# A change to a kernel

A Trainium2 kernel in Tile for eight cores. Each change is traced through the code before it is run; then its result is given, and at the end why.

## The reference

~~~python
import numpy as np
import jax
import jax.numpy as jnp
def _softmax(x, axis=-1):
    return jax.nn.softmax(x, axis=axis)
def _gelu(x):
    return jax.nn.gelu(x, approximate=True)
def _silu(x):
    return jax.nn.silu(x)
def _sigmoid(x):
    return jax.nn.sigmoid(x)
def _layernorm(x, axis=-1, eps=1e-05):
    m = jnp.mean(x, axis=axis, keepdims=True)
    v = jnp.var(x, axis=axis, keepdims=True)
    return (x - m) / jnp.sqrt(v + eps)
def _scatter_add(tgt, idx, src, axis=0):
    return tgt.at[idx].add(src)
def _segment_sum(src, seg, n):
    return jax.ops.segment_sum(src, seg, n)
kernel_name = 'mk_seq_postln_d1_jaxref_r8_422bff'
def setup_float32(seed: int=0):
    np.random.seed(seed)
    _w = jnp.asarray
    def _L0_attn_setup():
        import jax, jax.numpy as jnp
        import numpy as np
        B, T, C, R = (8, 128, 128, 64)
        EPS = 1e-05
        key = jax.random.key(0)
        ks = jax.random.split(key, 8)
        x = jax.random.normal(ks[0], (B, T, C), dtype=jnp.float32)
        W_attn = jax.random.normal(ks[1], (3 * C, C), dtype=jnp.float32) * 0.02
        W_proj = jax.random.normal(ks[2], (C, C), dtype=jnp.float32) * 0.02
        lora_attn_A = jax.random.normal(ks[3], (C, R), dtype=jnp.float32) * 0.02
        lora_attn_B = jax.random.normal(ks[4], (R, 3 * C), dtype=jnp.float32) * 0.02
        lora_proj_A = jax.random.normal(ks[5], (C, R), dtype=jnp.float32) * 0.02
        lora_proj_B = jax.random.normal(ks[6], (R, C), dtype=jnp.float32) * 0.02
        bn_gamma = jnp.ones((3 * C,), dtype=jnp.float32)
        bn_beta = jnp.zeros((3 * C,), dtype=jnp.float32)
        return {'x': x, 'W_attn': W_attn, 'W_proj': W_proj, 'lora_attn_A': lora_attn_A, 'lora_attn_B': lora_attn_B, 'lora_proj_A': lora_proj_A, 'lora_proj_B': lora_proj_B, 'bn_gamma': bn_gamma, 'bn_beta': bn_beta}
    _L0_attn_in = _L0_attn_setup()
    def _L0_ffn_setup():
        import jax, jax.numpy as jnp
        import numpy as np
        B, L, D = (4, 256, 128)
        E, K, S = (8, 2, 2)
        F = 176
        SCALE = 1.0
        INIT = 0.02
        def _swiglu(x, wg, wu, wd):
            return jax.nn.silu(x @ wg) * (x @ wu) @ wd
        key = jax.random.key(0)
        ks = jax.random.split(key, 8)
        return {'hidden_states': jax.random.normal(ks[0], (B, L, D), jnp.float32), 'gate_w': jax.random.normal(ks[1], (D, E), jnp.float32) * INIT, 'exp_gate': jax.random.normal(ks[2], (E, D, F), jnp.float32) * INIT, 'exp_up': jax.random.normal(ks[3], (E, D, F), jnp.float32) * INIT, 'exp_down': jax.random.normal(ks[4], (E, F, D), jnp.float32) * INIT, 'sh_gate': jax.random.normal(ks[5], (S, D, F), jnp.float32) * INIT, 'sh_up': jax.random.normal(ks[6], (S, D, F), jnp.float32) * INIT, 'sh_down': jax.random.normal(ks[7], (S, F, D), jnp.float32) * INIT}
    _L0_ffn_in = _L0_ffn_setup()
    _d = {'L0_attn_x': _L0_attn_in['x'], 'L0_attn_W_attn': _L0_attn_in['W_attn'], 'L0_attn_W_proj': _L0_attn_in['W_proj'], 'L0_attn_lora_attn_A': _L0_attn_in['lora_attn_A'], 'L0_attn_lora_attn_B': _L0_attn_in['lora_attn_B'], 'L0_attn_lora_proj_A': _L0_attn_in['lora_proj_A'], 'L0_attn_lora_proj_B': _L0_attn_in['lora_proj_B'], 'L0_attn_bn_gamma': _L0_attn_in['bn_gamma'], 'L0_attn_bn_beta': _L0_attn_in['bn_beta'], 'L0_ffn_gate_w': _L0_ffn_in['gate_w'], 'L0_ffn_exp_gate': _L0_ffn_in['exp_gate'], 'L0_ffn_exp_up': _L0_ffn_in['exp_up'], 'L0_ffn_exp_down': _L0_ffn_in['exp_down'], 'L0_ffn_sh_gate': _L0_ffn_in['sh_gate'], 'L0_ffn_sh_up': _L0_ffn_in['sh_up'], 'L0_ffn_sh_down': _L0_ffn_in['sh_down']}
    _x0 = _d['L0_attn_x']
    _d['L0_attn_x'] = jax.random.normal(jax.random.fold_in(jax.random.key(0), 1), (4, 512, 128), dtype=_x0.dtype)
    del _x0
    return _d
def reference_float32(L0_attn_x, L0_attn_W_attn, L0_attn_W_proj, L0_attn_lora_attn_A, L0_attn_lora_attn_B, L0_attn_lora_proj_A, L0_attn_lora_proj_B, L0_attn_bn_gamma, L0_attn_bn_beta, L0_ffn_gate_w, L0_ffn_exp_gate, L0_ffn_exp_up, L0_ffn_exp_down, L0_ffn_sh_gate, L0_ffn_sh_up, L0_ffn_sh_down):
    def _L0_attn_ref(x, W_attn, W_proj, lora_attn_A, lora_attn_B, lora_proj_A, lora_proj_B, bn_gamma, bn_beta):
        import jax, jax.numpy as jnp
        import numpy as np
        B, T, C, R = (8, 128, 128, 64)
        EPS = 1e-05
        Bb, Tt, Cc = x.shape
        Wm_attn = W_attn + (lora_attn_A @ lora_attn_B).reshape(W_attn.shape)
        xa = jnp.einsum('btc,dc->btd', x, Wm_attn)
        mean = xa.mean(axis=(0, 1))
        var = xa.var(axis=(0, 1))
        xa = (xa - mean) * jax.lax.rsqrt(var + EPS) * bn_gamma + bn_beta
        q, k, v = jnp.split(xa, 3, axis=-1)
        scale = 1.0 / jnp.sqrt(jnp.asarray(Cc, dtype=x.dtype))
        att = jnp.einsum('btc,bsc->bts', q, k) * scale
        causal = jnp.tril(jnp.ones((Tt, Tt), dtype=bool))
        att = jnp.where(causal[None, :, :], att, -jnp.inf)
        att = jax.nn.softmax(att, axis=-1)
        y = jnp.einsum('bts,bsc->btc', att, v)
        y = jnp.einsum('btc,dc->btd', y, W_proj)
        Wm_proj = W_proj + (lora_proj_A @ lora_proj_B).reshape(W_proj.shape)
        y = jnp.einsum('btc,dc->btd', y, Wm_proj)
        return y
    def _L0_ffn_ref(hidden_states, gate_w, exp_gate, exp_up, exp_down, sh_gate, sh_up, sh_down):
        import jax, jax.numpy as jnp
        import numpy as np
        B, L, D = (4, 256, 128)
        E, K, S = (8, 2, 2)
        F = 176
        SCALE = 1.0
        INIT = 0.02
        def _swiglu(x, wg, wu, wd):
            return jax.nn.silu(x @ wg) * (x @ wu) @ wd
        Bx, Lx, Dx = hidden_states.shape
        x = hidden_states.reshape(-1, Dx)
        T = x.shape[0]
        shared = jnp.zeros_like(x)
        for i in range(sh_gate.shape[0]):
            shared = shared + _swiglu(x, sh_gate[i], sh_up[i], sh_down[i])
        logits = x @ gate_w
        probs = jax.nn.softmax(logits.astype(jnp.float32), axis=-1)
        w, sel = jax.lax.top_k(probs, K)
        w = w / jnp.sum(w, axis=-1, keepdims=True)
        w = w.astype(hidden_states.dtype)
        Wte = jnp.zeros((T, exp_gate.shape[0]), hidden_states.dtype)
        Wte = Wte.at[jnp.arange(T)[:, None], sel].add(w)
        routed = jnp.zeros_like(x)
        for e in range(exp_gate.shape[0]):
            routed = routed + Wte[:, e:e + 1] * _swiglu(x, exp_gate[e], exp_up[e], exp_down[e])
        out = shared + SCALE * routed
        return out.reshape(Bx, Lx, Dx)
    x = L0_attn_x
    x = _layernorm(x + _L0_attn_ref(x, L0_attn_W_attn, L0_attn_W_proj, L0_attn_lora_attn_A, L0_attn_lora_attn_B, L0_attn_lora_proj_A, L0_attn_lora_proj_B, L0_attn_bn_gamma, L0_attn_bn_beta), axis=-1)
    x = _layernorm(x + _L0_ffn_ref(x, L0_ffn_gate_w, L0_ffn_exp_gate, L0_ffn_exp_up, L0_ffn_exp_down, L0_ffn_sh_gate, L0_ffn_sh_up, L0_ffn_sh_down), axis=-1)
    return x
_drawn_inputs = setup_float32
def setup_float32(seed=0):
    import zlib
    import numpy as np
    out = dict(_drawn_inputs(seed))
    spreads = {'L0_attn_bn_gamma': (1.0, 0.6), 'L0_attn_bn_beta': (0.0, 0.8)}
    factors = {'L0_attn_W_attn': 5.357,
     'L0_attn_W_proj': 4.666,
     'L0_attn_lora_attn_A': 8.0,
     'L0_attn_lora_attn_B': 8.0,
     'L0_attn_lora_proj_A': 8.0,
     'L0_attn_lora_proj_B': 8.0,
     'L0_ffn_gate_w': 8.0,
     'L0_ffn_exp_gate': 8.0,
     'L0_ffn_exp_up': 8.0,
     'L0_ffn_exp_down': 8.0,
     'L0_ffn_sh_gate': 5.932,
     'L0_ffn_sh_up': 5.907,
     'L0_ffn_sh_down': 5.878}
    for name, (base, spread) in spreads.items():
        noise = np.random.default_rng([zlib.crc32(name.encode()), seed]).standard_normal(out[name].shape)
        drawn = base * np.exp(spread * noise) if base else spread * noise
        out[name] = jnp.asarray(drawn.astype(out[name].dtype))
    for name, factor in factors.items():
        out[name] = (out[name] * factor).astype(out[name].dtype)
    return out
def setup_inputs():
    return {k: jnp.asarray(v).astype(jnp.bfloat16) for k, v in setup_float32(0).items()}
def reference(**inputs):
    out = reference_float32(**{k: v.astype(jnp.float32) for k, v in inputs.items()})
    return jax.tree.map(lambda v: v.astype(jnp.bfloat16), out)
~~~

## The kernel

This version passes the check below.

~~~python
from contextlib import ExitStack
import ml_dtypes
import numpy as np
import concourse.bass as bass
from concourse import mybir
from concourse.libnrt import (
    PhysicalAddress,
    get_dma_mask_from_physical,
    logical_to_physical_core_id,
)
F32 = mybir.dt.float32
F32R = mybir.dt.float32r
BF16 = mybir.dt.bfloat16
ALU = mybir.AluOpType
ACTF = mybir.ActivationFunctionType
AX = mybir.AxisListType
POOL = mybir.EngineType.Pool
NEG = -1.0e30
EPS = 1e-5
def input_shard_spec():
    return {}
def kernel(tc, ins, outs):
    nc = tc.nc
    P = 128
    N_TOK = 2048
    E = P + 8
    x = ins["L0_attn_x"]
    out = outs[0]
    sc = 1.0 / float(np.sqrt(128.0))
    tri = np.arange(P)
    strict = np.where(tri[None, :] < tri[:, None], 0.0, NEG)
    incl = np.where(tri[None, :] <= tri[:, None], 0.0, NEG)
    mask_tab = nc.inline_tensor(np.stack([strict, incl]).astype(ml_dtypes.bfloat16), name="mask_tab")
    with ExitStack() as ctx:
        cp = ctx.enter_context(tc.tile_pool(name="const", bufs=1))
        wk = ctx.enter_context(tc.tile_pool(name="work", bufs=2))
        ps = ctx.enter_context(tc.tile_pool(name="ps", bufs=8, space=bass.MemoryType.PSUM))
        ctx.enter_context(tc.manual_schedule())
        def psum(shape, dtype=F32):
            return ps.tile(shape, dtype, tag="ps", name="ps")
        def sb(shape, dtype, name):
            return cp.tile(shape, dtype, name=name)
        mm = nc.tensor.matmul
        xs = sb([P, 8, 258], BF16, "xs")
        nc.vector.memset(xs[:, :, 0:1], 1.0)
        nc.vector.memset(xs[:, :, 257:258], 1.0)
        dummy = sb([P, 2], F32, "dummy")
        nc.vector.memset(dummy[:], 0.0)
        nc.scalar.activation(dummy[:, 0:1], dummy[:, 0:1], ACTF.Exp)
        warm = sb([P, 512], BF16, "warm")
        nc.vector.memset(warm[:], 0.0)
        A1 = sb([P, 64], BF16, "A1")
        B1 = sb([64, 384], BF16, "B1")
        W3 = sb([P, 3, P], BF16, "W3")
        xv = x[:, :, :].flatten().rearrange("(p n c) -> p n c", p=P, n=8)
        nc.gpsimd.dma_start(out=B1[:], in_=ins["L0_attn_lora_attn_B"][:, :])
        nc.sync.dma_start(out=A1[:], in_=ins["L0_attn_lora_attn_A"][:, :])
        nc.sync.dma_start(out=W3[:], in_=ins["L0_attn_W_attn"][:, :].rearrange("(i t) c -> i t c", t=3))
        for m in range(0, 8, 2):
            nc.sync.dma_start(out=xs[:, m:m + 2, 1:257], in_=xv[:, m:m + 2, :])
        pid_a = nc.scalar.partition_id()
        bq = pid_a // 2
        hq = pid_a % 2
        xk = sb([P, 2, 2, P], BF16, "xk")
        xb = x[:, :, :].rearrange("b (h p j) c -> b h p j c", h=2, j=2)
        own = xb[bass.ds(bq, 1), :, :, bass.ds(hq, 1), :].rearrange("b h p j c -> p (b h j) c")
        oth = xb[bass.ds(bq, 1), :, :, bass.ds(1 - hq, 1), :].rearrange("b h p j c -> p (b h j) c")
        hold = sb([P, 1], BF16, "hold")
        nc.scalar.copy(hold[:], A1[:, 0:1])
        nc.scalar.dma_start(out=xk[:, :, 0, :], in_=own)
        nc.scalar.dma_start(out=xk[:, :, 1, :], in_=oth)
        mask = sb([P, 4, P], BF16, "mask")
        nc.scalar.dma_start(
            out=mask[:, 3, :], in_=mask_tab[bass.ds(hq, 1), :, :].rearrange("o p s -> p (o s)")
        )
        ident = sb([P, P], BF16, "ident")
        nc.gpsimd.memset(ident[:], 1.0)
        nc.gpsimd.affine_select(
            out=ident[:], in_=ident[:], compare_op=ALU.is_equal, fill=0.0, base=0, pattern=[[-1, P]],
            channel_multiplier=1,
        )
        A2 = sb([P, 64], BF16, "A2")
        B2 = sb([64, P], BF16, "B2")
        Wp = sb([P, P], BF16, "Wp")
        gbr = sb([6, P], BF16, "gbr")
        gw = sb([P, 8], BF16, "gw")
        nc.sync.dma_start(out=gbr[0:3, :], in_=ins["L0_attn_bn_gamma"][:].rearrange("(b j) -> b j", j=P))
        nc.sync.dma_start(out=gbr[3:6, :], in_=ins["L0_attn_bn_beta"][:].rearrange("(b j) -> b j", j=P))
        nc.gpsimd.dma_start(out=gw[:], in_=ins["L0_ffn_gate_w"][:, :])
        nc.gpsimd.dma_start(out=A2[:], in_=ins["L0_attn_lora_proj_A"][:, :])
        nc.gpsimd.dma_start(out=B2[:], in_=ins["L0_attn_lora_proj_B"][:, :])
        nc.gpsimd.dma_start(out=Wp[:], in_=ins["L0_attn_W_proj"][:, :])
        wg = sb([P, 1408 + 384], BF16, "wg")
        wu = sb([P, 1408 + 384], BF16, "wu")
        wd = sb([P, 14, P], BF16, "wd")
        pid_s = nc.sync.partition_id()
        mhalf = sb([P, 2], F32, "mhalf")
        nc.vector.memset(mhalf[:], -0.5)
        epst = sb([P, 1], F32, "epst")
        nc.vector.memset(epst[:], EPS)
        identf = sb([P, P], F32, "identf")
        nc.vector.memset(mask[:, 0:3, :], 0.0)
        nc.vector.memset(wg[:, 1760:1792], 0.0)
        nc.vector.memset(wu[:, 1760:1792], 0.0)
        nc.vector.memset(wd[96:128, 13, :], 0.0)
        nc.vector.tensor_copy(identf[:], ident[:])
        identr = sb([P, P], F32R, "identr")
        nc.vector.tensor_copy(identr[:], ident[:])
        cent = sb([P, E], BF16, "cent")
        nc.vector.tensor_scalar(cent[:, 0:P], ident[:], -1.0 / P, None, ALU.add)
        nc.gpsimd.affine_select(
            out=mask[:, 2, :], in_=mask[:, 2, :], compare_op=ALU.is_ge, fill=NEG, base=0, pattern=[[-1, P]],
            channel_multiplier=1,
        )
        warm_ps = psum([P, 512])
        def keep_warm(n, cols=512):
            for _ in range(n):
                mm(warm_ps[:, 0:cols], lhsT=warm[:, 0:P], rhs=warm[:, 0:cols], start=True, stop=True)
        keep_warm(3)
        keep_warm(1, 256)
        near = [sb([P, 3, 2, P], BF16, f"near{h}") for h in range(2)]
        far = [sb([P, 2, P], BF16, f"far{h}") for h in range(2)]
        cc = ctx.enter_context(
            tc.collective(
                replica_groups=[list(range(8))], shared_outs=[t[:] for t in near + far], sems=4
            )
        )
        m2_ps = psum([P, 130])
        mm(m2_ps[:], lhsT=warm[:, 0:P], rhs=warm[:, 0:130], start=True, stop=False)
        at_ps = psum([64, P], BF16)
        nc.tensor.transpose(at_ps[:], A1[:], ident[:])
        AT = sb([64, P], BF16, "AT")
        nc.vector.tensor_copy(AT[:], at_ps[:])
        wt_ps = psum([P, 384])
        wt3 = wt_ps[:].rearrange("c (i t) -> c t i", t=3)
        for s in range(3):
            mm(wt3[:, s, :], lhsT=W3[:, s, :], rhs=ident[:], start=(s == 0), stop=False)
        for s in range(3):
            mm(wt3[:, s, :], lhsT=B1[:, s * P:(s + 1) * P], rhs=AT[:], start=False, stop=(s == 2))
        WT = sb([P, 384], F32, "WT")
        nc.vector.tensor_copy(WT[:], wt_ps[:])
        WTh = sb([P, 256], BF16, "WTh")
        nc.scalar.copy(WTh[:], WT[:, 0:256])
        WTl = sb([P, 256], BF16, "WTl")
        nc.vector.tensor_sub(WTl[:], WT[:, 0:256], WTh[:])
        gb_ps = psum([P, 6], BF16)
        gb = sb([P, 2, 3], F32, "gb")
        cst = sb([P, 2], F32, "cst")
        gks = sb([P, 1], F32, "gks")
        for m in range(8):
            mm(m2_ps[:, 0:129], lhsT=xs[:, m, 1:129], rhs=xs[:, m, 0:129], start=False, stop=False)
            mm(m2_ps[:, 1:130], lhsT=xs[:, m, 129:257], rhs=xs[:, m, 129:258], start=False, stop=(m == 7))
        m2 = sb([P, 129], F32, "m2")
        nc.vector.tensor_scalar(m2[:, 1:129], m2_ps[:, 1:129], 1.0 / N_TOK, None, ALU.mult)
        nc.vector.tensor_scalar(
            m2[:, 0:1], m2_ps[:, 0:1], m2_ps[:, 129:130], 1.0 / N_TOK, ALU.add, ALU.mult
        )
        wm_ps = psum([P, 3, P])
        for b in range(3):
            nc.tensor.transpose(wm_ps[:, b, :], WT[:, b * P:(b + 1) * P], identf[:])
        cg_ps = psum([P, 8])
        mm(cg_ps[:], lhsT=cent[:, 0:P], rhs=gw[:], start=True, stop=True)
        Wqk = sb([P, 2, 129], F32, "Wqk")
        nc.scalar.copy(Wqk[:, :, 1:129], wm_ps[:, 0:2, :])
        Wv = sb([P, 129], F32, "Wv")
        Wm = [Wqk[:, 0, :], Wqk[:, 1, :], Wv[:]]
        nmean = [w[:, 0:1] for w in Wm]
        xt_ps = psum([P, 4, P], BF16)
        for h in range(2):
            for o in range(2):
                nc.tensor.transpose(xt_ps[:, 2 * h + o, :], xk[:, h, o, :], ident[:])
        cg = sb([P, 8], F32, "cg")
        A2f = sb([P, 64], F32, "A2f")
        nc.gpsimd.tensor_copy(A2f[:], A2[:])
        nc.vector.tensor_copy(cg[:], cg_ps[:])
        st_ps = [psum([P, 129]) for _ in range(3)]
        for b in range(2):
            mm(st_ps[b][:], lhsT=WT[:, b * P:(b + 1) * P], rhs=m2[:], start=True, stop=True)
        nc.tensor.transpose(gb_ps[:], gbr[:], ident[0:6, 0:6])
        a2_ps = psum([64, E])
        mm(a2_ps[:, 0:P], lhsT=A2[:], rhs=cent[:, 0:P], start=True, stop=True)
        mm(a2_ps[:, P:E], lhsT=A2f[:], rhs=cg[:], start=True, stop=True)
        mm(st_ps[2][:], lhsT=WT[:, 2 * P:3 * P], rhs=m2[:], start=True, stop=True)
        xkT = sb([P, 2, 2, P], BF16, "xkT")
        nc.scalar.copy(xkT[:].rearrange("c h o p -> c (h o) p"), xt_ps[:])
        nc.scalar.copy(Wv[:, 1:129], wm_ps[:, 2, :])
        A2T = sb([64, E], F32, "A2T")
        B2f = sb([64, P], F32, "B2f")
        pace = sb([P, 1], BF16, "pace")
        nc.scalar.copy(A2T[:], a2_ps[:])
        nc.gpsimd.tensor_copy(pace[:], xk[:, 1, 1, 0:1])
        Wpf = sb([P, P], F32, "Wpf")
        nc.gpsimd.tensor_copy(Wpf[:], Wp[:])
        nc.gpsimd.tensor_copy(B2f[:], B2[:])
        nc.gpsimd.tensor_copy(wg[:, 1408:1409], pace[:])
        cgh = cent[:, P:E]
        cgl = sb([P, 8], BF16, "cgl")
        nc.gpsimd.tensor_copy(cgh, cg[:])
        nc.gpsimd.tensor_sub(cgl[:], cg[:], cgh)
        for w, shn in ((wg, "L0_ffn_sh_gate"), (wu, "L0_ffn_sh_up")):
            nc.sync.dma_start(
                out=w[:, 1408:1760].rearrange("c (s f) -> c s f", s=2),
                in_=ins[shn][:, :, :].rearrange("s c f -> c s f"),
            )
        for w, exn in ((wg, "L0_ffn_exp_gate"), (wu, "L0_ffn_exp_up")):
            nc.sync.dma_start(
                out=w[:, 0:1408].rearrange("c (e f) -> c e f", e=8),
                in_=ins[exn][:, :, :].rearrange("e c f -> c e f"),
            )
        shd = ins["L0_ffn_sh_down"][:, :, :].rearrange("s f d -> (s f) d")
        nc.sync.dma_start(out=wd[:, 11:13, :], in_=shd[0:256, :].rearrange("(k p) d -> p k d", p=P))
        nc.sync.dma_start(out=wd[0:96, 13, :], in_=shd[256:352, :])
        nc.sync.dma_start(
            out=wd[:, 0:11, :],
            in_=ins["L0_ffn_exp_down"][:, :, :].flatten().rearrange("(p k d) -> p k d", p=P, k=11),
        )
        q_ps = psum([P, 2, P])
        mm(q_ps[:], lhsT=WTh[:, 0:P], rhs=xkT[:, :, 0, :], start=True, stop=False)
        mm(q_ps[:], lhsT=WTl[:, 0:P], rhs=xkT[:, :, 0, :], start=False, stop=True)
        k_ps = [psum([P, 2, P]) for _ in range(2)]
        def keys(h):
            mm(k_ps[h][:], lhsT=WTh[:, P:2 * P], rhs=xkT[:, h, :, :], start=True, stop=False)
            mm(k_ps[h][:], lhsT=WTl[:, P:2 * P], rhs=xkT[:, h, :, :], start=False, stop=True)
        keys(0)
        wpt_ps = psum([P, E])
        mm(wpt_ps[:], lhsT=B2f[:], rhs=A2T[:], start=True, stop=False)
        mm(wpt_ps[:, 0:P], lhsT=Wp[:], rhs=cent[:, 0:P], start=False, stop=False)
        mm(wpt_ps[:, P:E], lhsT=Wpf[:], rhs=cg[:], start=False, stop=True)
        keys(1)
        ve3 = sb([P, 3], F32, "ve3")
        var = sb([P, 3], F32, "var")
        rst = sb([P, 3], F32, "rst")
        junk = [sb([P, 129], F32, f"junk{b}") for b in range(3)]
        def variance(b):
            nc.vector.tensor_tensor_reduce(
                out=junk[b][:], in0=st_ps[b][:], in1=Wm[b], scale=1.0, scalar=EPS, op0=ALU.mult,
                op1=ALU.add, accum_out=ve3[:, b:b + 1],
            )
        def first(b):
            nc.vector.tensor_scalar(nmean[b], st_ps[b][:, 0:1], -1.0, None, ALU.mult)
        def rstd(lo, hi):
            nc.gpsimd.tensor_tensor(rst[:, lo:hi], var[:, lo:hi], mhalf[:, 0:hi - lo], ALU.pow)
        first(0)
        variance(0)
        first(1)
        nc.vector.tensor_copy(gb[:].rearrange("p a b -> p (a b)"), gb_ps[:])
        variance(1)
        nc.vector.tensor_scalar(var[:, 0:2], ve3[:, 0:2], EPS, None, ALU.max)
        rstd(0, 2)
        first(2)
        variance(2)
        nc.vector.tensor_scalar(gks[:], gb[:, 0, 1:2], sc, None, ALU.mult)
        nc.vector.tensor_scalar(var[:, 2:3], ve3[:, 2:3], EPS, None, ALU.max)
        rstd(2, 3)
        nc.vector.tensor_mul(cst[:, 0:1], gks[:], gb[:, 0, 0:1])
        nc.vector.tensor_mul(cst[:, 1:2], gks[:], gb[:, 1, 0:1])
        c10 = sb([P, 2], F32, "c10")
        qc = sb([P, 2, P], F32, "qc")
        nc.scalar.activation(qc[:], q_ps[:], ACTF.Identity, bias=nmean[0], scale=1.0)
        WpT = sb([P, E], F32, "WpT")
        kT = sb([P, 2, 2 * P], F32, "kT")
        nc.scalar.copy(kT[:, 0, :], k_ps[0][:].rearrange("c o p -> c (o p)"))
        nc.scalar.copy(WpT[:], wpt_ps[:])
        nc.scalar.copy(kT[:, 1, :], k_ps[1][:].rearrange("c o p -> c (o p)"))
        s0_ps = psum([P, 2, P])
        s1_ps = psum([P, 4, P])
        mm(s0_ps[:], lhsT=ident[:], rhs=mask[:, 2:4, :], start=True, stop=False)
        mm(s1_ps[:], lhsT=ident[:], rhs=mask[:], start=True, stop=False)
        nc.vector.scalar_tensor_tensor(
            out=c10[:, 0:1], in0=rst[:, 0:1], scalar=rst[:, 1:2], in1=cst[:, 0:1], op0=ALU.mult, op1=ALU.mult
        )
        nc.vector.tensor_mul(c10[:, 1:2], rst[:, 1:2], cst[:, 1:2])
        qs = [sb([P, P], F32, "qs0"), sb([P, P], F32, "qs1")]
        nc.vector.tensor_scalar(qs[0][:], qc[:, 0, :], c10[:, 0:1], c10[:, 1:2], ALU.mult, ALU.add)
        nc.scalar.activation(qs[1][:], qc[:, 1, :], ACTF.Identity, bias=c10[:, 1:2], scale=c10[:, 0:1])
        MT = sb([P, E], F32, "MT")
        mt_ps = psum([P, E])
        mm(mt_ps[:], lhsT=Wpf[:], rhs=WpT[:], start=True, stop=True)
        av = sb([P, 2], F32, "av")
        nc.vector.tensor_mul(av[:, 0:1], rst[:, 2:3], gb[:, 0, 2:3])
        aMT = sb([P, E], F32, "aMT")
        bbc = sb([P, P], F32, "bbc")
        nc.vector.tensor_scalar(aMT[:], mt_ps[:], av[:, 0:1], None, ALU.mult)
        nc.scalar.copy(MT[:], mt_ps[:])
        nc.vector.scalar_tensor_tensor(
            out=av[:, 1:2], in0=nmean[2], scalar=av[:, 0:1], in1=gb[:, 1, 2:3], op0=ALU.mult, op1=ALU.add
        )
        mm(s0_ps[:], lhsT=qs[0][:], rhs=kT[:, 0, :], start=False, stop=True)
        g_ps = psum([P, E])
        mm(g_ps[:], lhsT=Wv[:, 1:129], rhs=aMT[:], start=True, stop=True)
        mm(s1_ps[:], lhsT=qs[1][:], rhs=kT[:], start=False, stop=True)
        Gh = sb([P, E], BF16, "Gh")
        Gl = sb([P, E], BF16, "Gl")
        xG = sb([P, 4, E], F32, "xG")
        xres = sb([P, 2, E], F32, "xres")
        nmax = [sb([P, 1], F32, f"nmax{h}") for h in range(2)]
        p_sb = [sb([P, 2 * h + 2, P], F32R, f"p{h}") for h in range(2)]
        lsum = [sb([P, 1], F32, f"lsum{h}") for h in range(2)]
        rl = [sb([P, 1], F32, f"rl{h}") for h in range(2)]
        pT = [sb([P, 2, P], F32, "pT0"), sb([P, 4, P], F32, "pT1")]
        z1 = [sb([P, E], F32, "z10"), sb([P, E], F32, "z11")]
        def flat(t):
            return t[:].rearrange("t a s -> t (a s)")
        def peak(h, s_ps):
            nc.vector.reduce_max(nmax[h][:], flat(s_ps), axis=AX.X, negate=True)
        def soften(h, s_ps):
            nc.scalar.activation(
                p_sb[h][:], s_ps[:], ACTF.Exp, bias=nmax[h][:], scale=1.0, accum_out=lsum[h][:]
            )
        def flip(h, i, copy):
            for a in range(2):
                nc.tensor.transpose(pt_ps[h + i][:, a, :], p_sb[h][:, 2 * i + a, :], identr[:])
            copy(pT[h][:, 2 * i:2 * i + 2, :], pt_ps[h + i][:])
        def mix(h, o_ps, blocks):
            for a in blocks:
                mm(o_ps[:], lhsT=pT[h][:, a, :], rhs=xG[:, a, :], start=(a == 0), stop=(a == 2 * h + 1))
        def residual(h, o_ps):
            nc.vector.scalar_tensor_tensor(
                out=z1[h][:], in0=o_ps[:], scalar=rl[h][:], in1=xres[:, h, :], op0=ALU.mult, op1=ALU.add
            )
        peak(0, s0_ps)
        nc.vector.tensor_copy(bbc[:], av[:, 1:2].to_broadcast([P, P]))
        nc.scalar.copy(Gh[:], g_ps[:])
        soften(0, s0_ps)
        nc.vector.tensor_sub(Gl[:], g_ps[:], Gh[:])
        peak(1, s1_ps)
        pt_ps = [psum([P, 2, P], F32R) for _ in range(3)]
        flip(0, 0, nc.scalar.copy)
        xg_ps = [psum([P, 2, E]) for _ in range(2)]
        for i in range(2):
            for o in range(2):
                for part, g in enumerate((Gh, Gl)):
                    mm(xg_ps[i][:, o, :], lhsT=xkT[:, i, o, :], rhs=g[:], start=(part == 0), stop=(part == 1))
        nc.scalar.copy(xG[:, 0:2, :], xg_ps[0][:])
        nc.vector.tensor_copy(xG[:, 2:4, :], xg_ps[1][:])
        r_ps = [psum([P, E]), None]
        def centred(h):
            mm(r_ps[h][:], lhsT=xkT[:, h, 0, :], rhs=cent[:], start=True, stop=False)
            mm(r_ps[h][:, P:E], lhsT=xkT[:, h, 0, :], rhs=cgl[:], start=False, stop=False)
            mm(r_ps[h][:], lhsT=bbc[:], rhs=MT[:], start=False, stop=True)
        centred(0)
        soften(1, s1_ps)
        o0_ps = psum([P, E])
        mix(0, o0_ps, range(2))
        nc.vector.reciprocal(rl[0][:], lsum[0][:])
        nc.vector.tensor_copy(xres[:, 0, :], r_ps[0][:])
        residual(0, o0_ps)
        flip(1, 0, nc.scalar.copy)
        x1 = [sb([P, P], F32, f"x1{h}") for h in range(2)]
        x1T = [sb([P, P], BF16, f"x1T{h}") for h in range(2)]
        nm = [sb([P, 1], F32, f"nm{h}") for h in range(2)]
        sq = [sb([P, P], F32, f"sq{h}") for h in range(2)]
        ve = [sb([P, 1], F32, f"ve{h}") for h in range(2)]
        rs = [sb([P, 1], F32, f"rs{h}") for h in range(2)]
        m8 = [sb([P, 8], F32, f"m8{h}") for h in range(2)]
        nmr = [sb([P, 1], F32, f"nmr{h}") for h in range(2)]
        th = [sb([P, 8], F32, f"th{h}") for h in range(2)]
        sel = [sb([P, 8], F32, f"sel{h}") for h in range(2)]
        wx = [sb([P, 8, 16], BF16, f"wx{h}") for h in range(2)]
        def power(h):
            nc.vector.tensor_tensor_reduce(
                out=sq[h][:], in0=z1[h][:, 0:P], in1=z1[h][:, 0:P], scale=1.0 / P, scalar=EPS, op0=ALU.mult,
                op1=ALU.add, accum_out=ve[h][:],
            )
        def rsqrt(h):
            nc.gpsimd.tensor_tensor(rs[h][:], ve[h][:], mhalf[:, 0:1], ALU.pow)
        def turn(src):
            t_ps = psum([P, P])
            nc.tensor.transpose(t_ps[:], src[:], identf[:])
            return t_ps
        def normal(h):
            nc.vector.tensor_scalar(x1[h][:], z1[h][:, 0:P], rs[h][:], None, ALU.mult)
        groups = [(11, 3), (0, 4), (4, 3), (7, 3), (10, 1)]
        def project(w, h, gi):
            c0, n = groups[gi]
            dst = psum([P, n, P])
            for k in range(n):
                ch = c0 + k
                if ch < 11:
                    lhsT = w[:, 0:1408].rearrange("c (p k) -> c k p", k=11)[:, ch, :]
                else:
                    lhsT = w[:, 1408 + (ch - 11) * P:1408 + (ch - 10) * P]
                mm(dst[:, k, :], lhsT=lhsT, rhs=x1T[h][:], start=True, stop=True)
            return dst
        def act(h, gi, g_ps):
            n = groups[gi][1]
            sg = wk.tile([P, 4, P], BF16, name="sg", bufs=8)
            nc.scalar.activation(sg[:, 0:n, :], g_ps[:], ACTF.Silu)
            return sg
        def weigh(eng, h, gi, sg, wb):
            c0, n = groups[gi]
            if c0 == 11:
                return sg
            sw = wk.tile([P, 4, P], BF16, name="sw", bufs=8)
            eng.tensor_mul(sw[:, 0:n, :], sg[:, 0:n, :], wb[:].unsqueeze(1).to_broadcast([P, n, P]))
            return sw
        def lift(h, gi, u_ps):
            c0, n = groups[gi]
            us = wk.tile([P, 4, P], BF16, name="us", bufs=8)
            nc.scalar.copy(us[:, 0:n, :], u_ps[:])
            return us
        def gated(h, gi, sw, u):
            n = groups[gi][1]
            hh = wk.tile([P, 4, P], BF16, name="hh", bufs=8)
            nc.vector.tensor_mul(hh[:, 0:n, :], sw[:, 0:n, :], u[:, 0:n, :])
            return hh
        def down(h, gi, hh, y_ps, last):
            c0, n = groups[gi]
            for k in range(n):
                mm(
                    y_ps, lhsT=hh[:, k, :], rhs=wd[:, c0 + k, :], start=False,
                    stop=(last and k == n - 1),
                )
        def send():
            for arm in tc.SwitchCoreId([POOL], n=128):
                r = arm.logical % 8
                base = arm.logical - r
                dst_phys = logical_to_physical_core_id(base, arm.node_id_4)
                if r:
                    pa = PhysicalAddress.from_phys(dst_phys, node_id=arm.node_id_4)
                    for h in range(2):
                        slot = far[h][:, r - 6, :] if r >= 6 else near[h][:, r // 2, r % 2, :]
                        cc.remote_dma(
                            slot, near[h][:, 0, 0, :], remote_sem=cc.sems[2 * h + (r >= 6)],
                            pid=pa.pnc, routing_id=pa.rid,
                            dma_engine_mask=get_dma_mask_from_physical(arm.pa.phys, dst_phys),
                        )
                else:
                    cc.wait_entry_barrier(synchronizes=[])
                    def lanes(ranks):
                        return sum(
                            get_dma_mask_from_physical(
                                logical_to_physical_core_id(base + rr, arm.node_id_4), dst_phys
                            ).bit_count()
                            for rr in ranks
                        )
                    for h in range(2):
                        cc.wait_inc(cc.sems[2 * h], lanes(range(1, 6)), acquire=[near[h][:]])
                        cc.wait_inc(cc.sems[2 * h + 1], lanes(range(6, 8)), acquire=[far[h][:]])
        y2_ps = [psum([P, 256]), psum([P, 256])]
        lgs = [z1[h][:, P:E] for h in range(2)]
        wbs = [y2_ps[h][:, 128:256] for h in range(2)]
        def top2(h):
            nc.vector.max(m8[h][:], lgs[h])
        def midpoint(h):
            nc.gpsimd.tensor_scalar(nm[h][:], m8[h][:, 0:1], m8[h][:, 1:2], -0.5, ALU.add, ALU.mult)
        def shifted(h):
            nc.gpsimd.tensor_mul(nmr[h][:], nm[h][:], rs[h][:])
        def squash(h):
            nc.scalar.activation(th[h][:], lgs[h], ACTF.Tanh, bias=nmr[h][:], scale=rs[h][:])
        def chosen(h):
            nc.vector.tensor_scalar(sel[h][:], lgs[h], m8[h][:, 1:2], 0.5, ALU.is_ge, ALU.mult)
        def weights(h):
            nc.vector.scalar_tensor_tensor(
                out=wx[h][:], in0=th[h][:].unsqueeze(2).to_broadcast([P, 8, 16]), scalar=1.0,
                in1=sel[h][:].unsqueeze(2).to_broadcast([P, 8, 16]), op0=ALU.add, op1=ALU.mult,
            )
        def spread(h):
            mm(wbs[h], lhsT=wx[h][:].rearrange("t e r -> t (e r)"), rhs=ident[:], start=True, stop=True)
        wb = [sb([P, P], BF16, f"wb{h}") for h in range(2)]
        gt, up, sg, us, sw, hh, flipped = {}, {}, {}, {}, {}, {}, {}
        def gate(*i):
            gt[i] = project(wg, *i)
        def rise(*i):
            up[i] = project(wu, *i)
        def silu(*i):
            sg[i] = act(*i, gt[i])
        def carry(*i):
            us[i] = lift(*i, up[i])
        def spin(*i, eng=nc.vector):
            sw[i] = weigh(eng, *i, sg[i], wb[i[0]])
        def join(*i):
            hh[i] = gated(*i, sw.get(i, sg[i]), us.get(i, up[i]))
        def fall(*i, last=False):
            down(*i, hh[i], y2_ps[i[0]][:, 0:P], last)
        def seed(h):
            mm(y2_ps[h][:, 0:P], lhsT=x1T[h][:], rhs=ident[:], start=True, stop=False)
        lst = [sb([P, 6], F32, f"lst{h}") for h in range(2)]
        lmv = [sb([P, 2], F32, f"lmv{h}") for h in range(2)]
        lrs = [sb([P, 1], F32, f"lrs{h}") for h in range(2)]
        def sums(h):
            nc.vector.bn_stats(lst[h][:], y2_ps[h][:, 0:P])
        def moments(h):
            nc.vector.bn_aggr(lmv[h][:], lst[h][:])
        def preload():
            nc.scalar.activation(dummy[:, 1:2], dummy[:, 1:2], ACTF.Sqrt)
        def root(h):
            nc.scalar.activation(lsd[h][:], lmv[h][:, 1:2], ACTF.Sqrt, bias=epst[:], scale=1.0)
        def invert(h):
            nc.vector.reciprocal(lrs[h][:], lsd[h][:])
        lsd = [sb([P, 1], F32, f"lsd{h}") for h in range(2)]
        yc = [sb([P, P], F32, f"yc{h}") for h in range(2)]
        def drop(h, eng):
            if eng is nc.scalar:
                eng.activation(yc[h][:], y2_ps[h][:, 0:P], ACTF.Identity, bias=lmv[h][:, 0:1], scale=-1.0)
            else:
                eng.tensor_scalar(yc[h][:], y2_ps[h][:, 0:P], lmv[h][:, 0:1], -1.0, ALU.subtract, ALU.mult)
        def finish(h):
            nc.vector.tensor_scalar(near[h][:, 0, 0, :], yc[h][:], lrs[h][:], -1.0, ALU.mult, ALU.mult)
        nc.scalar.activation(dummy[:, 1:2], dummy[:, 1:2], ACTF.Silu)
        power(0)
        rsqrt(0)
        flip(1, 1, nc.vector.tensor_copy)
        r_ps[1] = psum([P, E])
        centred(1)
        nc.vector.tensor_copy(xres[:, 1, :], r_ps[1][:])
        nc.vector.reciprocal(rl[1][:], lsum[1][:])
        top2(0)
        midpoint(0)
        shifted(0)
        o1_ps = psum([P, E])
        mix(1, o1_ps, range(4))
        normal(0)
        flipped["x", 0] = turn(x1[0])
        chosen(0)
        residual(1, o1_ps)
        nc.scalar.copy(x1T[0][:], flipped["x", 0][:])
        gate(0, 4)
        squash(0)
        gate(0, 0)
        power(1)
        top2(1)
        gate(0, 1)
        rsqrt(1)
        weights(0)
        gate(0, 2)
        chosen(1)
        spread(0)
        normal(1)
        midpoint(1)
        silu(0, 4)
        nc.vector.tensor_copy(wb[0][:], wbs[0])
        silu(0, 0)
        rise(0, 0)
        silu(0, 1)
        rise(0, 4)
        flipped["x", 1] = turn(x1[1])
        join(0, 0)
        silu(0, 2)
        shifted(1)
        spin(0, 4, eng=nc.gpsimd)
        spin(0, 1)
        nc.scalar.copy(x1T[1][:], flipped["x", 1][:])
        spin(0, 2, eng=nc.gpsimd)
        rise(0, 1)
        squash(1)
        gate(0, 3)
        gate(1, 1)
        join(0, 4)
        weights(1)
        silu(0, 3)
        silu(1, 1)
        gate(1, 3)
        rise(0, 2)
        spread(1)
        spin(0, 3, eng=nc.gpsimd)
        gate(1, 2)
        gate(1, 0)
        join(0, 1)
        nc.scalar.copy(wb[1][:], wbs[1])
        rise(0, 3)
        silu(1, 2)
        join(0, 2)
        rise(1, 1)
        join(0, 3)
        spin(1, 2)
        seed(0)
        rise(1, 0)
        silu(1, 0)
        join(1, 0)
        seed(1)
        silu(1, 3)
        carry(1, 1)
        rise(1, 3)
        fall(0, 0)
        rise(1, 2)
        gate(1, 4)
        fall(0, 3)
        spin(1, 1, eng=nc.gpsimd)
        carry(1, 3)
        fall(0, 2)
        spin(1, 3, eng=nc.gpsimd)
        silu(1, 4)
        fall(0, 4)
        spin(1, 4, eng=nc.gpsimd)
        fall(0, 1, last=True)
        join(1, 2)
        fall(1, 0)
        join(1, 1)
        rise(1, 4)
        join(1, 3)
        sums(0)
        fall(1, 2)
        fall(1, 1)
        preload()
        join(1, 4)
        moments(0)
        fall(1, 3)
        drop(0, nc.vector)
        fall(1, 4, last=True)
        root(0)
        sums(1)
        invert(0)
        moments(1)
        finish(0)
        root(1)
        drop(1, nc.vector)
        invert(1)
        finish(1)
        send()
        ov = out[:, :, :].rearrange("b (h p j) c -> h p b (j c)", h=2, j=2)
        for h in range(2):
            nc.sync.dma_start(
                out=ov[h][:, 0:3, :], in_=near[h][:].rearrange("p b j c -> p b (j c)"), cond=(pid_s == 0)
            )
            nc.scalar.dma_start(
                out=ov[h][:, 3, :], in_=far[h][:].rearrange("p j c -> p (j c)"), cond=(pid_a == 0)
            )
~~~

## The check

Each version is built for the chip and then run in the instruction-level simulator with its race detector on. The run must end, and the outputs must be finite and agree with the reference within bounds. A version can fail by a data race, a semaphore race, a deadlock, NaN or inf, wrong values, a read of memory that it has not written, or a refusal by the build. The simulator fills memory that was never written with NaN and refuses most reads of bytes that still belong to an earlier tile. Tile gives a tile its slot at its first write; tiles of one tag take their slots in the order in which the code first writes them, while other ready work may be reordered; a deadlock over slots is found when the kernel is built.

## Change 1, to the kernel above

~~~diff
--- before.py
+++ after.py
@@ -42,8 +42,8 @@
             return cp.tile(shape, dtype, name=name)
         mm = nc.tensor.matmul
         xs = sb([P, 8, 258], BF16, "xs")
-        nc.vector.memset(xs[:, :, 0:1], 1.0)
-        nc.vector.memset(xs[:, :, 257:258], 1.0)
+        nc.vector.memset(xs[:, :, 0:1], 1.0 / N_TOK)
+        nc.vector.memset(xs[:, :, 257:258], 1.0 / N_TOK)
         dummy = sb([P, 2], F32, "dummy")
         nc.vector.memset(dummy[:], 0.0)
         nc.scalar.activation(dummy[:, 0:1], dummy[:, 0:1], ACTF.Exp)
@@ -150,19 +150,16 @@
         for m in range(8):
             mm(m2_ps[:, 0:129], lhsT=xs[:, m, 1:129], rhs=xs[:, m, 0:129], start=False, stop=False)
             mm(m2_ps[:, 1:130], lhsT=xs[:, m, 129:257], rhs=xs[:, m, 129:258], start=False, stop=(m == 7))
-        m2 = sb([P, 129], F32, "m2")
-        nc.vector.tensor_scalar(m2[:, 1:129], m2_ps[:, 1:129], 1.0 / N_TOK, None, ALU.mult)
-        nc.vector.tensor_scalar(
-            m2[:, 0:1], m2_ps[:, 0:1], m2_ps[:, 129:130], 1.0 / N_TOK, ALU.add, ALU.mult
-        )
+        m2 = sb([P, 130], F32, "m2")
+        nc.vector.tensor_scalar(m2[:], m2_ps[:], 1.0 / N_TOK, None, ALU.mult)
         wm_ps = psum([P, 3, P])
         for b in range(3):
             nc.tensor.transpose(wm_ps[:, b, :], WT[:, b * P:(b + 1) * P], identf[:])
         cg_ps = psum([P, 8])
         mm(cg_ps[:], lhsT=cent[:, 0:P], rhs=gw[:], start=True, stop=True)
-        Wqk = sb([P, 2, 129], F32, "Wqk")
+        Wqk = sb([P, 2, 130], F32, "Wqk")
         nc.scalar.copy(Wqk[:, :, 1:129], wm_ps[:, 0:2, :])
-        Wv = sb([P, 129], F32, "Wv")
+        Wv = sb([P, 130], F32, "Wv")
         Wm = [Wqk[:, 0, :], Wqk[:, 1, :], Wv[:]]
         nmean = [w[:, 0:1] for w in Wm]
         xt_ps = psum([P, 4, P], BF16)
@@ -173,7 +170,7 @@
         A2f = sb([P, 64], F32, "A2f")
         nc.gpsimd.tensor_copy(A2f[:], A2[:])
         nc.vector.tensor_copy(cg[:], cg_ps[:])
-        st_ps = [psum([P, 129]) for _ in range(3)]
+        st_ps = [psum([P, 130]) for _ in range(3)]
         for b in range(2):
             mm(st_ps[b][:], lhsT=WT[:, b * P:(b + 1) * P], rhs=m2[:], start=True, stop=True)
         nc.tensor.transpose(gb_ps[:], gbr[:], ident[0:6, 0:6])
@@ -230,14 +227,16 @@
         ve3 = sb([P, 3], F32, "ve3")
         var = sb([P, 3], F32, "var")
         rst = sb([P, 3], F32, "rst")
-        junk = [sb([P, 129], F32, f"junk{b}") for b in range(3)]
+        junk = [sb([P, 130], F32, f"junk{b}") for b in range(3)]
         def variance(b):
             nc.vector.tensor_tensor_reduce(
                 out=junk[b][:], in0=st_ps[b][:], in1=Wm[b], scale=1.0, scalar=EPS, op0=ALU.mult,
                 op1=ALU.add, accum_out=ve3[:, b:b + 1],
             )
         def first(b):
-            nc.vector.tensor_scalar(nmean[b], st_ps[b][:, 0:1], -1.0, None, ALU.mult)
+            nc.vector.tensor_scalar(
+                Wm[b][:, 0:130:129], st_ps[b][:, 0:1].to_broadcast([P, 2]), st_ps[b][:, 129:130], -1.0, ALU.add, ALU.mult
+            )
         def rstd(lo, hi):
             nc.gpsimd.tensor_tensor(rst[:, lo:hi], var[:, lo:hi], mhalf[:, 0:hi - lo], ALU.pow)
         first(0)
~~~

### Trace

**Step 1. Hunks in order.**
- Hunk 1: the fill of `xs[:, :, 0:1]` and `xs[:, :, 257:258]` goes from 1.0 to `1.0 / N_TOK`. Same bytes, BF16, VectorE.
- Hunk 2: `m2` grows from [P,129] to [P,130]. Two `tensor_scalar` instructions become one over all of `m2_ps[:]`, multiplying by `1.0 / N_TOK`. `Wqk` and `Wv` rows go from 129 to 130 columns.
- Hunk 3: `st_ps` tiles (tag "ps") go from [P,129] to [P,130].
- Hunk 4: `junk{b}` grows to 130. `first(b)` now writes columns 0 and 129 of `Wm[b]` from `st_ps[b]` columns 0 and 129.

**Step 2. The fill value.** `N_TOK` is 2048, so the fill is 2^-11, a power of two, exact in BF16. Is any other reader of these columns affected? Columns 0 and 257 of `xs` are read only by the two matmuls in `for m in range(8)`, through `xs[:, m, 0:129]` and `xs[:, m, 129:258]`. The loads write `xs[:, m:m + 2, 1:257]`, which leaves both columns alone. The fill therefore reaches only `m2_ps` columns 0 and 129.

**Step 3. The moment loop by hand.** The group opens with `mm(m2_ps[:], lhsT=warm..., start=True, stop=False)`, which writes zeros to all 130 columns.
- m = 0, first matmul: output columns 0:129. Column 0 gains sum over the partitions of xA[p,c] * 2^-11; columns 1:129 gain xA^T xA.
- m = 0, second matmul: output columns 1:130. Columns 1:129 gain xB^T xB, and column 129 gains sum of xB[p,c] * 2^-11.
- m = 3 does the same for its two tokens per partition.
- m = 7 ends with `stop=True`.

At the end column 0 holds SA/2048, column 129 holds SB/2048, and the middle holds the raw second moment, where SA + SB is the channel sum over all 2048 tokens. Columns 0 and 129 therefore already hold halves of the mean.

**Step 4. The new evacuation.** `nc.vector.tensor_scalar(m2[:], m2_ps[:], 1.0 / N_TOK, None, ALU.mult)` covers all 130 columns. Is column 0 excluded from this scale? The slice is `m2_ps[:]`, so it is not.
- Columns 1:129 become raw/2048, the proper second moment.
- Column 0 becomes SA/2048/2048, and column 129 becomes SB/2048/2048.

In the version before, the fill was 1.0 and column 0 became (SA + SB)/2048, scaled once. The two new columns together now stand for the mean divided by 2048. Could a later line multiply by 2048 and restore it? That is followed next.

**Step 5. Through `st_ps` to `nmean`.** `mm(st_ps[b][:], lhsT=WT[:, b * P:(b + 1) * P], rhs=m2[:], start=True, stop=True)` is linear, so `st_ps[b]` column 0 plus column 129 equals mean(xa)/2048. `first(b)` computes (st0 + st129) * -1.0 and stores it in columns 0 and 129 of `Wm[b]`. The only constants are `ALU.add` with `st_ps[b][:, 129:130]` and -1.0. No factor of 2048 returns, so `nmean[b]` is -mean/2048 where the reference needs -mean.

**Step 6. Through `variance`.** The reduce adds st0*W0 + st129*W129 + the middle. The middle is E[xa^2]. The ends give (st0 + st129) * -(st0 + st129) = -mean^2/2048^2, where -mean^2 is needed. With 1/N_TOK applied once, the same algebra would give exactly -mean^2, so the two-column form is sound and only the scale is off. The variance is too large by about mean^2, stays positive, and is floored by `ALU.max` with EPS. No NaN arises from `ALU.pow`.

**Step 7. How far the output moves.** Inputs are standard normal over 2048 tokens, so a channel mean is about 1/sqrt(2048) = 0.022 of its deviation. Is that too small to matter?
- The variance error is about 0.0005 relative, which is negligible.
- Query: `qc` takes `bias=nmean[0]`, so each q channel is off by about 0.022*gamma, with gamma rms near 1.43. Logits move by about 0.03 * 1.43 = 0.045.
- Value: `av[:, 1:2]` uses `in0=nmean[2]`, so every token's v shifts by about 0.03 rms. W_proj has row norm 0.093*11.3 = 1.06. W_proj plus the LoRA product has entry deviation about 0.225, row norm 2.5. The shift in y is about 0.03 * 2.7 = 0.085.
- The residual sum has deviation near 3, so the value shift is near 2.7 percent. The logit change adds an error of similar or larger size.

The sum is roughly 4 to 5 percent on `x1`, before top-2 routing, where a token with close second and third logits can switch expert. BF16 rounding is about 0.4 percent. The printed text does not give the bounds, so a loose one could still admit this. The kernel's high/low splits (`WTh`/`WTl`, `Gh`/`Gl`) keep its own error far below that size.

**Step 8. Legality of the new operands.** `0:130:129` names indices 0 and 129, both inside 130 columns. `st_ps[b][:, 0:1].to_broadcast([P, 2])` is one PSUM tensor input, and `st_ps[b][:, 129:130]` is a pointer scalar. The Trainium skill's PSUM page says VectorE may take at most one PSUM tensor input and that pointer scalars do not count. Both are fp32, and the output is SBUF. Legal.

**Step 9. Unwritten bytes.** `Wm[b]` column 129 is read by `variance(b)`; its writer is `first(b)`, called before it for b = 0, 1 and 2. Columns 1:129 come from `Wqk[:, :, 1:129]` and `Wv[:, 1:129]`. `m2` is fully written, and the `st_ps` matmul writes all 130 columns. Nothing is read unwritten.

**Step 10. Space and order.** 130 fp32 is 520 bytes, within one 2 KiB bank, and the count and order of "ps" tiles is unchanged. The SBUF tiles grow by a few words per partition. `first(b)` and `variance(b)` both run on VectorE, and Tile tracks the dependence through `Wm[b]`. No wait was removed by hand.

**Step 11. Weighing.** No race, hang, unwritten read or refusal was found. One fault is certain on every schedule: the first moment is divided by 2048 twice, once by the fill and once by the `m2` scale, so batch-norm's mean is practically not subtracted from q and v. The results stay finite. The forecast is wrong values, with the remaining doubt resting on how wide the bounds are, since the true means are small.

Verdict before the run: it gives wrong values (chance of passing: 14 in 100).

### Result

The version gave wrong values.

~~~text
AssertionError: relative error 8.951094e-02 > 2e-2
assert 0.08951094388126557 < 0.02
~~~

## Trying a fix

Step 4 found this fault: the `1.0 / N_TOK` fill of `xs` columns 0 and 257 meets the scale over `m2_ps[:]`. The relative error 8.951094e-02 against 2e-2 is that lost mean. One factor must go; a 1.0 fill keeps the single evacuation.

~~~diff
--- before.py
+++ after.py
@@ -43,6 +43,6 @@
         mm = nc.tensor.matmul
         xs = sb([P, 8, 258], BF16, "xs")
-        nc.vector.memset(xs[:, :, 0:1], 1.0 / N_TOK)
-        nc.vector.memset(xs[:, :, 257:258], 1.0 / N_TOK)
+        nc.vector.memset(xs[:, :, 0:1], 1.0)
+        nc.vector.memset(xs[:, :, 257:258], 1.0)
         dummy = sb([P, 2], F32, "dummy")
         nc.vector.memset(dummy[:], 0.0)
~~~

With the fill at 1.0, `m2` columns 0 and 129 hold SA/2048 and SB/2048, so `first(b)` stores -mean in both end columns and `variance(b)` subtracts mean squared exactly once. Shapes, instruction order and dependences stay as in the version that ran to its comparison, so no new space or race risk arises. What remains is a second numerical fault hidden behind the first, and the algebra of the two-column form leaves little room for one. Chance of passing: 96 in 100.

The patched version passed the check.

The patched version passed, so the widened tiles, the single scale over `m2_ps[:]` and the two-column `first(b)` agree with the reference within the bounds once the fill is 1.0; it was not run on a chip. The patch cures the fault and adds no order. It gives up only the pre-scaled fill.

## Why change 1 failed

The rule is plain arithmetic in the code: each moment may be divided by the token count once. Before the change a fill of 1.0 left raw sums in the end columns of `m2_ps`, and each of the two `tensor_scalar` instructions divided its own columns once. A chip would be harmed as well, since 2^-11 is exact in BF16 and the same instructions compute the same wrong mean.

The trace in hindsight. The forecast was right. Steps 4 and 5 decided it: both scales were followed and no line multiplies by 2048. The patched version bears out step 6, where the two-column form was called sound apart from the scale.

The figures recount: 1/sqrt(2048) is 0.022, gamma rms exp(0.36) is 1.43, row norms are 1.06 and 2.5, and the value shift is about 0.085 when the mean shift is taken as 0.0315, which step 7 prints rounded to 0.03. In step 7 "The residual sum has deviation near 3" and "roughly 4 to 5 percent on `x1`" are estimates without a derivation. The reported error is for the final output, so it does not test them, and no run separates the value shift, the logits and switched experts. Step 7's open doubt about the bounds is settled: the limit is 2e-2.

To carry over. When a normalising factor moves into a constant fill column that a matmul sums, follow that column through every later scale to its use and count how often the factor is applied; do this above all where one evacuation now covers columns that had separate ones.
